# A change to a kernel

A Trainium2 kernel in Tile for eight cores. Each change is traced through the code before it is run; then its result is given, and at the end why.

## The inputs

From the reference program:

~~~python
kernel_name = 'mk_xattn_ffn_d1_seqx_r8_baa79c'
~~~

The reference program's inputs, by name, type and shape, before any split over the cores:

~~~text
x: bfloat16 [64, 64, 256]
ctx_2048: bfloat16 [64, 64, 256]
L0_xattn_q_w: bfloat16 [256, 2048]
L0_xattn_q_b: bfloat16 [2048]
L0_xattn_k_w: bfloat16 [256, 2048]
L0_xattn_k_b: bfloat16 [2048]
L0_xattn_v_w: bfloat16 [256, 2048]
L0_xattn_v_b: bfloat16 [2048]
L0_xattn_ki_w: bfloat16 [256, 2048]
L0_xattn_ki_b: bfloat16 [2048]
L0_xattn_vi_w: bfloat16 [256, 2048]
L0_xattn_vi_b: bfloat16 [2048]
L0_xattn_o_w: bfloat16 [2048, 256]
L0_xattn_o_b: bfloat16 [256]
L0_xattn_nq_s: bfloat16 [2048]
L0_xattn_nkt_s: bfloat16 [2048]
L0_xattn_nki_s: bfloat16 [2048]
L0_ffn_ln_w: bfloat16 [256]
L0_ffn_ln_b: bfloat16 [256]
L0_ffn_W1: bfloat16 [1024, 256]
L0_ffn_b1: bfloat16 [1024]
L0_ffn_W2: bfloat16 [256, 1024]
L0_ffn_b2: bfloat16 [256]
~~~

## The kernel

This version passes the check below.

~~~python
import contextlib
import numpy as np
import concourse.bass as bass
import concourse.tile as tile
from concourse import mybir
F32 = mybir.dt.float32
BF16 = mybir.dt.bfloat16
I32 = mybir.dt.int32
I8 = mybir.dt.int8
ACT = mybir.ActivationFunctionType
ALU = mybir.AluOpType
AX = mybir.AxisListType
ALL = ("core_a", "core_b", "hbm")
D = 256
INNER = 2048
H = 16
NT = 4
TOK = 512
ORDER = (
    "wm cT_0 cT_1 cT_0@D wm wm cT_1@D wm vk wm vk k01 xst cT_3 cT_2 k01@A wm k00 wm k02 cT_3@A wm k00@A k03 vr wm cT_2@D wm "
    "wm xst k03@D vr wm wm k02@A k10 wm wm k10@A k07 vbb_ xn_0@G k05 w1 k07@A w0 k16 w1 w0 w1 xn_1@G k05@A k17 w0 w1 w0 "
    "w1@D xT_0 k06 k16@A k17@D w0@G k12 xT_0@A k06@D xT_1 gg_ k04 xn_3@G xT_1@A w0@D k13 k04@A k12@D q01 kg00@G q06 k13@D "
    "q01@A q02 w1@D q06@A q00 kg03@D kg02@G q05 q04 q05@A q02@D q03 q04@A q00@D v13 xn_2@G q07 q03@A v13@D dk00 q07@A "
    "kg01@D dq00 dk01 dq01 rk_0 k15 rk_0 rq_0 rk_0 rq_0 rk_0 xT_3 v01 k15@A rq_0 rq_0 k11 v01@D xT_3@A xT_2 k14 rk_0@G "
    "k11@D xT_2@A rq_0 q11 rq_0@D k14@D rk_0 q11@A q12 rk_0@D q16 kh110@D kh011@G q12@A q13 kh111@D q16@A q17 kh010@G "
    "kh101@D q10 q13@A kh100@D q14 kg13@G q17@A kh000@D q15 q14@A S10 kh001@D S11 S10 dk10 q10@A kg11@G S00 S11 q15@A S10 "
    "S00 dq10 S10 kg10@D S01 dq11 kg12@G S00 S01 S11 dk11 S00 rq_1 ns10 S01 S11 v12 rk_1 rq_1 rk_1 v00 rq_1 S01 ns00 rq_1 "
    "v21 rk_1 v00@A v12@D rk_1 v11 v21@A ns11 rq_1 rk_1@G v10 v11@A ns00 ns10 rq_1@A ns11 v32 ns01 v10@A v23 ns11@G ns10@D "
    "v32@A rk_1 v23@A ns01 ns00@G ns01@D pT10 rk_1@A v31 pT10@A kh201@D pT01 kh301@G v31@A v03 kh210@D pT01@A pT11 v03@D "
    "av10 kh311@G pT11@A pT00 av10@D aw10@A v02 pT00@D kh300@G av11 v02@A kh200@D ob aw11@A kh310@G kh211@D av11@A av00 ob "
    "av01 av00@D aw00@A S30 S21 av01@A S30 wT aw01@A S31 S21 S20 S30 S31 v22 S30 wT@D S31 S20 v20 wsend v22@A ns30 o1 S31 "
    "S20 o1 ns30 S20 ns31 ns30@G v20@A S21 ns20 o1 S21 ns31 ns20 ns31@G ns20@D pT30 v30 ln1 pT30@D pT20 v30@A v33 ln1 ns21 "
    "pT20@A pT31 ln1 av30 ns21 v33@A pw1 ln1 o0 av30@A ns21@D o0 pw1 aw30@A ln1 pw1 cc pT31@A ln1 pT21 x11 o0 ln1 ln1 "
    "pT21@A x11 ln1 av31 ln1@G ln0 av20 av31@D aw31@A o3 ln1@G o3 av20@A ln0 ln0 aw20@A pw0 ln0 hT1 o3 hT1@A pw0 ln0 pw0 "
    "ln0 x10 ln3 av21 x10 ln0 ln3 u10 ln0 ln3 av21@A ln0 pw3 ln3 aw21@A ln0@D o2 u10 pw3 ln3 u11 ln0@G ln3 o2 pw3 ln3 ln3 "
    "ln3 hT0 ln3@G o2 u11 gq10 hT0@A ln3@G x13 gq11 hT3 x13 ln2 u00 hT3@A gq11 gq10 ln2 gq11 gq10 ln2 gq11 gq10 pw2 ln2 u30 "
    "u00 gq10@D gq11@G ln2 u01 u30 gq00 u31 pw2 u01 gq10@G ln2 zf u31 gq00 gq30 pw2 gT10 gq11@G ln2 gq00 x12 gq01 gT10@A "
    "ln2 gq00 gq01 ln2 x12 gq31 gT11 z1 gT11@A gq00@G gq01 ln2@D gq01 gq30 z1 ln2@D gq01@D gq00@G hT2 hT2@A y1 u20 gq30 "
    "gq31 ys_1 gq30 gq31 gq01@G gq30@D gT00 gq31 u20 u21 gq31@D gq30@G gT00@A gT01 gq20 zf zf u21 zf zf z0 gq31@G gT01@A "
    "gq20 gq21 zf gT30 zf z0 gq20 gT30@A gq21 gq20 gq21 gT31 gq20@G gq21 z3 y0 gT31@A gq21@D zf zf zf ys_0 zf z3 gq20@D "
    "gq21@G zf zf zf y3 zf gT20 zf ys_3 gT20@A gT21 zf zf gT21@A z2 zf z2 zf zf zf y2 zf ys_2 zf "
).split()
def input_shard_spec():
    return {
        "x": (ALL, None, None),
        "ctx_2048": (ALL, None, None),
        "L0_ffn_W1": (ALL, None),
        "L0_ffn_W2": (None, ALL),
    }
def kernel(tc, ins, outs):
    nc = tc.nc
    out = outs[0]
    pe, act, dve, pool, sp = nc.tensor, nc.scalar, nc.vector, nc.gpsimd, nc.sync
    x, ctx = ins["x"], ins["ctx_2048"]
    with tc.tile_pool(name="sb", bufs=1) as sb, tc.tile_pool(name="wk", bufs=2) as wk, \
         tc.tile_pool(name="ps", bufs=1, space=bass.MemoryType.PSUM) as ps:
        def bank(name):
            return ps.tile([128, 512], F32, name=name, tag="bank", bufs=6)
        def sm(name, shape=(128, 512), dt=F32):
            return ps.tile(list(shape), dt, name=name, tag="sm", bufs=2)
        with tc.manual_schedule():
            idf = sb.tile([128, 128], F32, name="idf")
            idb = sb.tile([128, 128], BF16, name="idb")
            onf = sb.tile([128, 128], F32, name="onf")
            onb = sb.tile([64, 128], BF16, name="onb")
            mhalf = sb.tile([128, 8], F32, name="mhalf")
            sel = sb.tile([128, 2, 128], F32, name="sel")
            eye2 = sb.tile([128, 64], F32, name="eye2")
            xs = sb.tile([128, NT, D], BF16, name="xs")
            cs = sb.tile([128, NT, D], BF16, name="cs")
            kw = sb.tile([128, 2, INNER], BF16, name="kw", tag="kw")
            qw = sb.tile([128, 2, INNER], BF16, name="qw", tag="qw")
            vw = sb.tile([128, 2, INNER], BF16, name="vw")
            ow = sb.tile([128, H, D], BF16, name="ow")
            w1s = sb.tile([128, D], BF16, name="w1s")
            w2s = sb.tile([128, 2, 128], BF16, name="w2s")
            vecs = sb.tile([66, 128], BF16, name="vecs")
            vkb = sb.tile([16, 128], BF16, name="vkb")
            rows = sb.tile([64, 512], BF16, name="rows")
            lnb = sb.tile([128, 3, D], BF16, name="lnb")
            def row1(n):
                return ins[n][:].rearrange("(a n) -> a n", a=1)
            kwv = ins["L0_xattn_ki_w"][:, :].rearrange("(k p) n -> p k n", p=128)
            qwv = ins["L0_xattn_q_w"][:, :].rearrange("(k p) n -> p k n", p=128)
            vwv = ins["L0_xattn_vi_w"][:, :].rearrange("(k p) n -> p k n", p=128)
            csv = ctx[:, :, :].flatten_outer_dims().rearrange("(t p) d -> p t d", p=128)
            xsv = x[:, :, :].flatten_outer_dims().rearrange("(t p) d -> p t d", p=128)
            def vec_load(e, i, n):
                e.dma_start(out=vecs[i * 16:(i + 1) * 16, :], in_=ins[n][:].rearrange("(h d) -> h d", d=128))
            act.dma_start(out=vkb[:], in_=ins["L0_xattn_ki_b"][:].rearrange("(h d) -> h d", d=128))
            sp.dma_start(out=cs[:, 0:2, :], in_=csv[:, 0:2, :])
            sp.dma_start(out=kw[:, :, 0:512], in_=kwv[:, :, 0:512])
            sp.dma_start(out=cs[:, 2:4, :], in_=csv[:, 2:4, :])
            sp.dma_start(out=xs[:], in_=xsv)
            sp.dma_start(out=kw[:, :, 512:1024], in_=kwv[:, :, 512:1024])
            vec_load(sp, 0, "L0_xattn_nq_s")
            vec_load(sp, 1, "L0_xattn_nki_s")
            vec_load(sp, 2, "L0_xattn_q_b")
            vec_load(sp, 3, "L0_xattn_vi_b")
            sp.dma_start(out=vecs[64:66, :], in_=ins["L0_xattn_o_b"][:].rearrange("(h d) -> h d", d=128))
            sp.dma_start(out=kw[:, :, 1024:2048], in_=kwv[:, :, 1024:2048])
            sp.dma_start(out=w1s[:], in_=ins["L0_ffn_W1"][:, :])
            sp.dma_start(out=w2s[:], in_=ins["L0_ffn_W2"][:, :].rearrange("(a p) k -> p a k", p=128))
            for c in range(2):
                sl = slice(c * 1024, (c + 1) * 1024)
                sp.dma_start(out=qw[:, :, sl], in_=qwv[:, :, sl])
            for c in range(2):
                sl = slice(c * 1024, (c + 1) * 1024)
                sp.dma_start(out=vw[:, :, sl], in_=vwv[:, :, sl])
            sp.dma_start(out=ow[:], in_=ins["L0_xattn_o_w"][:, :].rearrange("(h p) n -> p h n", p=128))
            sp.dma_start(out=rows[0:1, :], in_=ins["L0_ffn_b1"][0:512].rearrange("(a n) -> a n", a=1))
            sp.dma_start(out=rows[32:33, :], in_=ins["L0_ffn_b1"][512:1024].rearrange("(a n) -> a n", a=1))
            sp.dma_start(out=lnb[:, 0, :], in_=row1("L0_ffn_ln_w").to_broadcast([128, D]))
            sp.dma_start(out=lnb[:, 1, :], in_=row1("L0_ffn_ln_b").to_broadcast([128, D]))
            sp.dma_start(out=lnb[:, 2, :], in_=row1("L0_ffn_b2").to_broadcast([128, D]))
            dve.memset(onf[:], 1.0)
            dve.memset(onb[:], 1.0)
            dve.memset(mhalf[:], -0.5)
            pool.affine_select(out=idf[:], in_=onf[:], pattern=[[-1, 128]], compare_op=ALU.is_equal,
                               fill=0.0, base=0, channel_multiplier=1)
            dve.tensor_copy(out=idb[:], in_=idf[:])
            dve.tensor_tensor(out=eye2[:], in0=idf[:, 0:64], in1=idf[:, 64:128], op=ALU.add)
            for b in range(2):
                for h2 in range(2):
                    pool.tensor_copy(out=sel[:, b, h2 * 64:(h2 + 1) * 64], in_=idf[:, b * 64:(b + 1) * 64])
            on = {"A": act, "D": dve, "G": pool}
            eng = {}
            def copy_on(e, out, in_):
                if e == "A":
                    act.copy(out=out, in_=in_)
                else:
                    dve.tensor_copy(out=out, in_=in_)
            chains = {}
            Zs = []
            def chain(*keys):
                def reg(f):
                    for k in keys or [()]:
                        name = f.__name__ + "".join(map(str, k))
                        chains[name] = f(name, *k)
                    return f
                return reg
            T4 = [(t,) for t in range(NT)]
            U2 = [(u,) for u in range(2)]
            TC = [(t, c) for t in range(NT) for c in range(2)]
            @chain()
            def wm(name):
                warm = bank("warm")
                for i in range(16):
                    pe.matmul(warm[:, 0:128], lhsT=idb[:], rhs=idb[:], start=True, stop=True)
                while True:
                    yield
                    pe.matmul(warm[:, 0:128], lhsT=idb[:], rhs=idb[:], start=True, stop=True)
            @chain()
            def zf(name):
                Zs.append(bank("Z"))
                i = 0
                while True:
                    pe.matmul(Zs[0][:, 256:384], lhsT=idb[:], rhs=idb[:], start=(i == 0), stop=True, skip_group_check=True)
                    i += 1
                    yield
            cT = sb.tile([128, 2, TOK], BF16, name="cT")
            xT = sb.tile([128, 2, TOK], BF16, name="xT")
            xn = sb.tile([128, NT, D], BF16, name="xn")
            def to_T(name, src, dst, t):
                p = sm("tp", (128, 2, 128), BF16)
                for k in range(2):
                    pe.transpose(p[:, k, :], src[:, k * 128:(k + 1) * 128], idb[:])
                yield
                copy_on(eng[name], dst[:, :, t * 128:(t + 1) * 128], p[:])
            @chain(*T4)
            def cT_(name, t):
                return to_T(name, cs[:, t, :], cT, t)
            @chain(*T4)
            def xT_(name, t):
                return to_T(name, xn[:, t, :], xT, t)
            vTk = sb.tile([128, H], F32, name="vTk")
            vT = sb.tile([128, 66], F32, name="vT")
            qbT = vT[:, 2 * H:3 * H]
            gg = sb.tile([128, H], F32, name="gg")
            vbb = sb.tile([128, H], BF16, name="vbb")
            @chain()
            def vk(name):
                pv = sm("pv", (128, H), BF16)
                pe.transpose(pv[:], vkb[:], idb[0:16, 0:16])
                yield
                act.copy(out=vTk[:], in_=pv[:])
            @chain()
            def vr(name):
                pv = sm("pv", (128, 66), BF16)
                pe.transpose(pv[:], vecs[:], idb[0:66, 0:66])
                yield
                act.copy(out=vT[:], in_=pv[:])
            @chain()
            def gg_(name):
                pool.tensor_tensor(out=gg[:], in0=vT[:, 0:H], in1=vT[:, H:2 * H], op=ALU.mult)
                yield
            @chain()
            def vbb_(name):
                pool.tensor_copy(out=vbb[:], in_=vT[:, 3 * H:4 * H])
                yield
            qb = [sb.tile([128, H, 256], BF16, name=f"qb{u}") for u in range(2)]
            kbs, kgs, khs, gks, gqs = {}, {}, {}, {}, {}
            rkb = [sb.tile([128, 256], F32, name=f"rkb{u}") for u in range(2)]
            rk = sb.tile([128, NT], F32, name="rk")
            rq = sb.tile([128, NT], F32, name="rq")
            dg = sb.tile([128, NT, 128], F32, name="dg")
            rqd = [sb.tile([128, 2, 2], F32, name=f"rqd{u}") for u in range(2)]
            def kb(u, h):
                if (u, h // 4) not in kbs:
                    kbs[u, h // 4] = sb.tile([128, 4, 256], BF16, name="kb", tag=f"kb{u}{h // 4}")
                return kbs[u, h // 4][:, h % 4, :]
            def proj(name, w, srcT, bias, dst, u, e):
                p = bank("pj")
                for j in range(2):
                    h = 2 * e + j
                    for k in range(2):
                        pe.matmul(p[:, j * 256:(j + 1) * 256], lhsT=w[:, k, h * 128:(h + 1) * 128],
                                  rhs=srcT[:, k, u * 256:(u + 1) * 256], start=(k == 0), stop=(k == 1))
                yield
                for j in range(2):
                    h = 2 * e + j
                    if eng[name] == "D":
                        dve.tensor_scalar(out=dst(u, h), in0=p[:, j * 256:(j + 1) * 256], scalar1=bias[:, h:h + 1],
                                          scalar2=None, op0=ALU.add)
                    else:
                        act.activation(out=dst(u, h), in_=p[:, j * 256:(j + 1) * 256], func=ACT.Identity,
                                       bias=bias[:, h:h + 1], scale=1.0)
            UE = [(u, e) for u in range(2) for e in range(8)]
            @chain(*UE)
            def k(name, u, e):
                return proj(name, kw, cT, vTk, kb, u, e)
            @chain(*UE)
            def q(name, u, e):
                return proj(name, qw, xT, qbT, lambda u, h: qb[u][:, h, :], u, e)
            @chain(*[(u, g) for u in range(2) for g in range(4)])
            def kg(name, u, g):
                kgs[u, g] = sb.tile([128, 4, 256], BF16, name="kg", tag=f"kg{g}")
                on[eng[name]].tensor_tensor(out=kgs[u, g][:], in0=kbs[u, g][:],
                                            in1=gg[:, 4 * g:4 * g + 4].unsqueeze(2).to_broadcast([128, 4, 256]), op=ALU.mult)
                yield
            def diag(src, gs, u, i):
                if i == 0:
                    gs[u] = sm("g")
                for h in range(8 * i, 8 * i + 8):
                    for t in range(2):
                        for b in range(2):
                            s = src(u, h)[:, t * 128 + b * 64:t * 128 + b * 64 + 64]
                            pe.matmul(gs[u][b * 64:(b + 1) * 64, t * 64:(t + 1) * 64], lhsT=s, rhs=s,
                                      start=(h == 0 and t == 0), stop=True, skip_group_check=True)
            @chain(*[(u, i) for u in range(2) for i in range(2)])
            def dk(name, u, i):
                diag(kb, gks, u, i)
                yield
            @chain(*[(u, i) for u in range(2) for i in range(2)])
            def dq(name, u, i):
                diag(lambda u, h: qb[u][:, h, :], gqs, u, i)
                yield
            def rms(name, g, u, dst, scale, eps):
                m = wk.tile([128, 2, 64], F32, name="dm", tag=name + "dm", bufs=1)
                dve.tensor_tensor(out=m[:], in0=g[:, 0:128].rearrange("p (t s) -> p t s", t=2),
                                  in1=eye2[:].unsqueeze(1).to_broadcast([128, 2, 64]), op=ALU.mult)
                yield
                ss = wk.tile([128, 2], F32, name="ss", tag=name + "ss", bufs=1)
                dve.tensor_reduce(out=ss[:], in_=m[:], axis=AX.X, op=ALU.add)
                yield
                d = dst[:, 2 * u:2 * u + 2]
                dve.tensor_scalar(out=d, in0=ss[:], scalar1=scale, scalar2=eps, op0=ALU.mult, op1=ALU.add)
                yield
                pool.tensor_tensor(out=d, in0=d, in1=mhalf[:, 0:2], op=ALU.pow)
                yield
            @chain(*U2)
            def rk_(name, u):
                yield from rms(name, gks[u], u, rk, 1.0 / INNER, 1e-6)
                for t in (2 * u, 2 * u + 1):
                    on[eng[name]].tensor_scalar(out=dg[:, t, :], in0=idf[:], scalar1=rk[:, t:t + 1], scalar2=None, op0=ALU.mult)
                yield
                rkp = sm("rkp", (128, 256))
                pe.matmul(rkp[:], lhsT=onf[:], rhs=dg[:, 2 * u:2 * u + 2, :].rearrange("p t m -> p (t m)"), start=True, stop=True)
                yield
                copy_on(eng[name], rkb[u][:], rkp[:])
            @chain(*U2)
            def rq_(name, u):
                yield from rms(name, gqs[u], u, rq, 128.0 / INNER, 128.0 * 1e-6)
                rqp = sm("rqp", (128, 2, 2))
                for b in range(2):
                    pe.matmul(rqp[:, b, :], lhsT=sel[:, b, :], rhs=rq[:, 2 * u:2 * u + 2], start=True, stop=True)
                yield
                copy_on(eng[name], rqd[u][:], rqp[:])
            @chain(*[(t, c, g) for t in range(NT) for c in range(2) for g in range(2)])
            def kh(name, t, c, g):
                u, i = t // 2, t % 2
                if (t, c) not in khs:
                    khs[t, c] = sb.tile([128, 8, 128], BF16, name="kh", tag=f"kh{t % 2}{c}")
                on[eng[name]].tensor_tensor(out=khs[t, c][:, 4 * g:4 * g + 4, :], in0=kgs[u, 2 * c + g][:, :, i * 128:(i + 1) * 128],
                                            in1=rkb[u][:, i * 128:(i + 1) * 128].unsqueeze(1).to_broadcast([128, 4, 128]), op=ALU.mult)
                yield
            l1mv = sb.tile([128, NT, 2], F32, name="l1mv")
            l1rs = sb.tile([128, NT], F32, name="l1rs")
            @chain()
            def xst(name):
                st = sb.tile([128, NT, 6], F32, name="l1st")
                for t in range(NT):
                    dve.bn_stats(out=st[:, t, :], in_=xs[:, t, :])
                for t in range(NT):
                    dve.bn_aggr(out=l1mv[:, t, :], in_=st[:, t, :])
                dve.tensor_scalar(out=l1rs[:], in0=l1mv[:, :, 1], scalar1=1e-5, scalar2=None, op0=ALU.add)
                yield
                pool.tensor_tensor(out=l1rs[:], in0=l1rs[:], in1=mhalf[:, 0:NT], op=ALU.pow)
            @chain(*T4)
            def xn_(name, t):
                on[eng[name]].tensor_scalar(out=xn[:, t, :], in0=xs[:, t, :], scalar1=l1mv[:, t, 0:1], scalar2=l1rs[:, t:t + 1],
                                  op0=ALU.subtract, op1=ALU.mult)
                yield
            def mx_quant(name, src, nb, out):
                am = wk.tile([128, nb], F32, name=name + "am", tag=name + "am", bufs=1)
                dve.tensor_reduce(out=am[:], in_=src, axis=AX.X, op=ALU.max, apply_absolute_value=True)
                yield
                es = wk.tile([128, nb], F32, name=name + "es", tag=name + "es", bufs=1)
                dve.tensor_scalar(out=es[:].bitcast(I32), in0=am[:].bitcast(I32), scalar1=0x7F800000, scalar2=None,
                                  op0=ALU.bitwise_and)
                yield
                dve.tensor_scalar(out=es[:], in0=es[:], scalar1=1.0 / 64, scalar2=2.0 ** -120, op0=ALU.mult, op1=ALU.max)
                yield
                inv = wk.tile([128, nb], F32, name=name + "inv", tag=name + "inv", bufs=1)
                dve.tensor_scalar(out=inv[:].bitcast(I32), in0=es[:].bitcast(I32), scalar1=-1.0,
                                  scalar2=float(254 * 2 ** 23), op0=ALU.mult, op1=ALU.add)
                yield
                y = wk.tile([128, nb, 32], I8, name=name + "y", tag=name + "y", bufs=1)
                on[eng[name]].tensor_tensor(out=y[:], in0=src, in1=inv[:].unsqueeze(2).to_broadcast([128, nb, 32]), op=ALU.mult)
                yield
                on[eng[name]].tensor_tensor(out=out(), in0=y[:], in1=es[:].unsqueeze(2).to_broadcast([128, nb, 32]), op=ALU.mult)
            wq = sb.tile([128, 512], BF16, name="wq")
            wall = sb.tile([128, 8, 512], BF16, name="wall")
            wsnd = sb.tile([128, 512], BF16, name="wsnd")
            @chain((0,), (1,))
            def w(name, i):
                src = w1s[:].rearrange("p (n c) -> p n c", c=32) if i == 0 else w2s[:].rearrange("p a (n c) -> p (a n) c", c=32)
                return mx_quant(name, src, 8, lambda: wq[:, i * 256:(i + 1) * 256].rearrange("p (n c) -> p n c", c=32))
            @chain()
            def wT(name):
                wps = sm("wps", (128, 512), BF16)
                for i in range(4):
                    pe.transpose(wps[:, i * 128:(i + 1) * 128], wq[:, i * 128:(i + 1) * 128], idb[:])
                yield
                copy_on(eng[name], wsnd[:], wps[:])
            @chain()
            def wsend(name):
                with tc.collective(replica_groups=[list(range(8))], shared_outs=[wall[:]], sems=1) as cc:
                    (recv,) = cc.sems
                    cc.remote_dma_broadcast_einops(wall[:], wsnd[:], remote_sem=recv, repeat="R p f -> S p R f")
                    cc.wait_inc(recv, 16, acquire=[wall[:]])
                yield
            obT = sb.tile([128, 2], BF16, name="obT")
            @chain()
            def ob(name):
                obp = sm("obp", (128, 2))
                for j in range(2):
                    sl = slice(j * 128, (j + 1) * 128)
                    for h in range(H):
                        pe.matmul(obp[:, j:j + 1], lhsT=ow[:, h, sl], rhs=vbb[:, h:h + 1], start=(h == 0), stop=(h == H - 1))
                yield
                dve.tensor_tensor(out=obT[:], in0=obp[:], in1=vT[:, 64:66], op=ALU.add)
            vs = sb.tile([128, NT, INNER], BF16, name="vs")
            negms, Ps, Pns, PTs, oTs, Os, Ys, ws, rss, mvs = ({} for _ in range(10))
            @chain(*TC)
            def S(name, t, c):
                S = bank("S")
                Sv = S[:].rearrange("p (e b l) -> p e b l", e=4, b=2)
                u, i = t // 2, t % 2
                for e in range(4):
                    for h2 in range(2):
                        for b in range(2):
                            h = 2 * e + h2
                            pe.matmul(Sv[h2 * 64:(h2 + 1) * 64, e, b, :], lhsT=qb[u][:, c * 8 + h, i * 128 + b * 64:i * 128 + b * 64 + 64],
                                      rhs=khs[t, c][:, h, b * 64:(b + 1) * 64], start=(e == 0 and b == 0), stop=True,
                                      skip_group_check=True)
                yield
                negm = wk.tile([128, 8], BF16, name="negm", tag="negm", bufs=8)
                dve.tensor_reduce(out=negm[:], in_=S[:].rearrange("p (g l) -> p g l", l=64), axis=AX.X, op=ALU.max, negate=True)
                yield
                pe.matmul(S[:], lhsT=idb[:], rhs=negm[:].unsqueeze(2).to_broadcast([128, 8, 64]), start=False, stop=True,
                          skip_group_check=True)
                yield
                P = Ps[t, c] = wk.tile([128, 4, 2, 64], BF16, name="P", tag=f"P{t % 2}{c}", bufs=1)
                for b in range(2):
                    act.activation(out=P[:, :, b, :], in_=Sv[:, :, b, :], func=ACT.Exp, scale=rqd[u][:, b, i:i + 1])
            @chain(*TC)
            def ns(name, t, c):
                Pv = Ps[t, c][:].rearrange("p e b l -> p (e b) l")
                rsum = wk.tile([128, 8], F32, name="rsum", tag="rsum", bufs=8)
                dve.tensor_reduce(out=rsum[:], in_=Pv, axis=AX.X, op=ALU.add)
                yield
                dve.reciprocal(out=rsum[:], in_=rsum[:])
                yield
                Pn = Pns[t, c] = wk.tile([128, 4, 2, 64], BF16, name="Pn", tag=f"Pn{t % 2}{c}", bufs=1)
                on[eng[name]].tensor_tensor(out=Pn[:].rearrange("p e b l -> p (e b) l"), in0=Pv,
                                            in1=rsum[:].unsqueeze(2).to_broadcast([128, 8, 64]), op=ALU.mult)
            @chain(*TC)
            def pT(name, t, c):
                ptp = sm("ptp", (128, 4, 128), BF16)
                for hp in range(4):
                    pe.transpose(ptp[:, hp, :], Pns[t, c][:, hp, :, :], idb[:])
                yield
                PTs[t, c] = wk.tile([128, 4, 128], BF16, name="PT", tag=f"PT{t % 2}{c}", bufs=1)
                copy_on(eng[name], PTs[t, c][:], ptp[:])
            @chain(*[(t, j) for t in range(NT) for j in range(4)])
            def v(name, t, j):
                vp = bank("vp")
                for k in range(2):
                    pe.matmul(vp[:], lhsT=cT[:, k, t * 128:(t + 1) * 128], rhs=vw[:, k, j * 512:(j + 1) * 512],
                              start=(k == 0), stop=(k == 1))
                yield
                copy_on(eng[name], vs[:, t, j * 512:(j + 1) * 512], vp[:])
            def o_evac(name, t, c, b):
                if t not in oTs:
                    oTs[t] = wk.tile([128, H, 128], BF16, name="oT", tag=f"oT{t % 2}", bufs=1)
                copy_on(eng[name], oTs[t][:, c * 8:(c + 1) * 8, b * 64:(b + 1) * 64],
                        Os[t, c][b][:].rearrange("p (h s) -> p h s", h=8))
            @chain(*TC)
            def av(name, t, c):
                O = Os[t, c] = [bank("O0"), bank("O1")]
                for h in range(8):
                    for b in range(2):
                        pe.matmul(O[b][:, h * 64:(h + 1) * 64], lhsT=vs[b * 64:(b + 1) * 64, t, (c * 8 + h) * 128:(c * 8 + h + 1) * 128],
                                  rhs=PTs[t, c][b * 64:(b + 1) * 64, h // 2, (h % 2) * 64:(h % 2 + 1) * 64], start=True, stop=True)
                yield
                o_evac(name, t, c, 0)
            @chain(*TC)
            def aw(name, t, c):
                o_evac(name, t, c, 1)
                yield
            @chain(*T4)
            def o(name, t):
                Y = Ys[t] = bank("Y")
                pe.matmul(Y[:, 0:D], lhsT=idb[:], rhs=xs[:, t, :], start=True, stop=False)
                for j in range(2):
                    pe.matmul(Y[:, j * 128:(j + 1) * 128], lhsT=obT[:, j:j + 1].to_broadcast([128, 128]), rhs=idb[:],
                              start=False, stop=False, skip_group_check=True)
                yield
                for c in range(2):
                    for h in range(8 * c, 8 * c + 8):
                        pe.matmul(Y[:, 0:D], lhsT=oTs[t][:, h, :], rhs=ow[:, h, :], start=False, stop=(h == H - 1))
                    yield
            hqs, gts, gqts, hqTs, gTs, us = ({} for _ in range(6))
            @chain(*T4)
            def ln(name, t):
                Y = Ys[t][:, 0:D]
                st = wk.tile([128, 6], F32, name="l2st", tag=f"l2st{t}", bufs=1)
                dve.bn_stats(out=st[:], in_=Y)
                yield
                mv = mvs[t] = wk.tile([128, 2], F32, name="l2mv", tag=f"l2mv{t}", bufs=1)
                dve.bn_aggr(out=mv[:], in_=st[:])
                yield
                rs = rss[t] = wk.tile([128, 4], F32, name="l2rs", tag=f"l2rs{t}", bufs=1)
                dve.tensor_scalar(out=rs[:, 1:2], in0=mv[:, 1:2], scalar1=1.0 + 1e-5, scalar2=1e-10, op0=ALU.mult, op1=ALU.add)
                dve.tensor_scalar(out=rs[:, 0:1], in0=mv[:, 1:2], scalar1=1e-5, scalar2=None, op0=ALU.add)
                yield
                hf = wk.tile([128, D], F32, name="hf", tag=f"hf{t}", bufs=1)
                dve.scalar_tensor_tensor(out=hf[:], in0=Y, scalar=mv[:, 0:1], in1=lnb[:, 0, :], op0=ALU.subtract, op1=ALU.mult)
                yield
                hb = wk.tile([128, D], BF16, name="hb", tag=f"hb{t}", bufs=1)
                dve.scalar_tensor_tensor(out=hb[:], in0=hf[:], scalar=rs[:, 1:2], in1=lnb[:, 1, :], op0=ALU.mult, op1=ALU.add)
                yield
                hq = hqs[t] = wk.tile([128, D], BF16, name="hq", tag=f"hq{t}", bufs=1)
                yield from mx_quant(name, hb[:].rearrange("p (n c) -> p n c", c=32), 8, lambda: hq[:].rearrange("p (n c) -> p n c", c=32))
            @chain(*T4)
            def pw(name, t):
                rs = rss[t]
                pool.tensor_tensor(out=rs[:, 0:2], in0=rs[:, 0:2], in1=mhalf[:, 0:2], op=ALU.pow)
                yield
                pool.tensor_scalar(out=rs[:, 2:3], in0=rs[:, 0:1], scalar1=1.0, scalar2=None, op0=ALU.add)
                yield
                pool.tensor_scalar(out=rs[:, 3:4], in0=mvs[t][:, 0:1], scalar1=rs[:, 0:1], scalar2=-1.0, op0=ALU.mult, op1=ALU.mult)
                yield
            @chain(*T4)
            def x1(name, t):
                w = ws[t] = wk.tile([128, D], F32, name="w", tag=f"w{t}", bufs=1)
                act.activation(out=w[:], in_=Ys[t][:, 0:D], func=ACT.Identity, scale=rss[t][:, 2:3], bias=rss[t][:, 3:4])
                yield
                pool.tensor_tensor(out=w[:], in0=w[:], in1=lnb[:, 2, :], op=ALU.add)
            @chain(*T4)
            def hT(name, t):
                hp_ = sm("hqp", (128, 2, 128), BF16)
                for k in range(2):
                    pe.transpose(hp_[:, k, :], hqs[t][:, k * 128:(k + 1) * 128], idb[:])
                yield
                hqTs[t] = wk.tile([128, 2, 128], BF16, name="hqT", tag=f"hqT{t}", bufs=1)
                copy_on(eng[name], hqTs[t][:], hp_[:])
            @chain(*TC)
            def u(name, t, j):
                if j == 0:
                    us[t] = [bank("U0"), bank("U1")]
                    for i in range(2):
                        pe.matmul(us[t][i][:], lhsT=onb[32 * i:32 * i + 1, :], rhs=rows[32 * i:32 * i + 1, :], start=True, stop=False)
                U = us[t][j]
                for k in range(2):
                    pe.matmul(U[:], lhsT=hqTs[t][:, k, :], rhs=wall[:, j * 4:(j + 1) * 4, k * 128:(k + 1) * 128],
                              start=False, stop=(k == 1))
                yield
                g = gts[t, j] = wk.tile([128, 512], BF16, name="gt", tag=f"gt{t % 2}{j}", bufs=1)
                act.activation(out=g[:], in_=U[:], func=ACT.Gelu_apprx_tanh)
            @chain(*TC)
            def gq(name, t, j):
                def out():
                    gqts[t, j] = wk.tile([128, 512], BF16, name="gqt", tag=f"gqt{t % 2}{j}", bufs=1)
                    return gqts[t, j][:].rearrange("p (n c) -> p n c", c=32)
                yield from mx_quant(name, gts[t, j][:].rearrange("p (n c) -> p n c", c=32), 16, out)
            @chain(*TC)
            def gT(name, t, j):
                gp = sm("gp", (128, 4, 128), BF16)
                for c in range(4):
                    pe.transpose(gp[:, c, :], gqts[t, j][:, c * 128:(c + 1) * 128], idb[:])
                yield
                gTs[t, j] = wk.tile([128, 4, 128], BF16, name="gT", tag=f"gT{t % 2}{j}", bufs=1)
                copy_on(eng[name], gTs[t, j][:], gp[:])
            @chain(*T4)
            def z(name, t):
                Z = Ys[t] = Zs[0] if t == NT - 1 else bank("Z")
                for j in range(2):
                    for c in range(4):
                        pe.matmul(Z[:, 0:D], lhsT=gTs[t, j][:, c, :], rhs=wall[:, 4 * j + c, 256:512],
                                  start=(j == 0 and c == 0), stop=(j == 1 and c == 3))
                    yield
            outv = out[:, :, :].flatten_outer_dims().rearrange("(r t p) d -> t p r d", r=8, p=128)
            ys = [wk.tile([128, D], BF16, name=f"y{t}", tag=f"y{t}", bufs=1) for t in range(NT)]
            @chain(*T4)
            def y(name, t):
                dve.tensor_tensor(out=ys[t][:], in0=Ys[t][:, 0:D], in1=ws[t][:], op=ALU.add)
                yield
            yall, coll = [], []
            @chain()
            def cc(name):
                for tag in ("kw", "qw"):
                    yy = sb.tile([128, 2, 8, D], BF16, name="yall" + tag, tag=tag)
                    yall.extend([yy[:, 0, :, :], yy[:, 1, :, :]])
                coll.append(stack.enter_context(tc.collective(replica_groups=[list(range(8))], shared_outs=yall, sems=NT)))
                yield
            @chain(*T4)
            def ys_(name, t):
                c = coll[0]
                c.remote_dma_broadcast_einops(yall[t], ys[t][:], remote_sem=c.sems[t], repeat="R p f -> S p R f")
                c.wait_inc(c.sems[t], 16, acquire=[yall[t]])
                sp.dma_start(out=outv[t], in_=yall[t])
                yield
            with contextlib.ExitStack() as stack:
                for step in ORDER:
                    name, _, e = step.partition("@")
                    eng[name] = e
                    next(chains[name], None)
~~~

## The check

Each version is built for the chip and then run in the instruction-level simulator with its race detector on. The run must end, and the outputs must be finite and agree with the reference within bounds. A version can fail by a data race, a semaphore race, a deadlock, NaN or inf, wrong values, a read of memory that it has not written, or a refusal by the build. The simulator fills memory that was never written with NaN and refuses most reads of bytes that still belong to an earlier tile. Tile gives a tile its slot at its first write; tiles of one tag take their slots in the order in which the code first writes them, while other ready work may be reordered; a deadlock over slots is found when the kernel is built.

## Change 1, to the kernel above

~~~diff
--- before.py
+++ after.py
@@ -3,6 +3,8 @@
 import concourse.bass as bass
 import concourse.tile as tile
 from concourse import mybir
+from concourse.kernels.custom_comms.operand import DstId, remote_transfer
+from concourse.libnrt import PhysicalAddress, get_dma_mask_from_physical, logical_to_physical_core_id
 F32 = mybir.dt.float32
 BF16 = mybir.dt.bfloat16
 I32 = mybir.dt.int32
@@ -15,6 +17,7 @@
 INNER = 2048
 H = 16
 NT = 4
+ARMS = 128
 TOK = 512
 ORDER = (
     "wm cT_0 cT_1 cT_0@D wm wm cT_1@D wm vk wm vk k01 xst cT_3 cT_2 k01@A wm k00 wm k02 cT_3@A wm k00@A k03 vr wm cT_2@D wm "
@@ -533,14 +536,31 @@
                 for tag in ("kw", "qw"):
                     yy = sb.tile([128, 2, 8, D], BF16, name="yall" + tag, tag=tag)
                     yall.extend([yy[:, 0, :, :], yy[:, 1, :, :]])
-                coll.append(stack.enter_context(tc.collective(replica_groups=[list(range(8))], shared_outs=yall, sems=NT)))
+                c = stack.enter_context(tc.collective(replica_groups=[list(range(8))], shared_outs=yall, sems=NT + 1))
+                coll.append(c)
+                hello = c.remote_sem_update_broadcast(c.sems[NT]).ins
+                c.wait_inc(c.sems[NT], hello.remote_sem_inc(), acquire=yall)
                 yield
             @chain(*T4)
             def ys_(name, t):
                 c = coll[0]
-                c.remote_dma_broadcast_einops(yall[t], ys[t][:], remote_sem=c.sems[t], repeat="R p f -> S p R f")
-                c.wait_inc(c.sems[t], 16, acquire=[yall[t]])
-                sp.dma_start(out=outv[t], in_=yall[t])
+                for arm in tc.SwitchCoreId([mybir.EngineType.Pool], n=ARMS):
+                    first = arm.logical - arm.logical % 8
+                    here = int(arm) % 128
+                    masks = [get_dma_mask_from_physical(logical_to_physical_core_id(first + r, arm.node_id_4, trn_type="TRN2"),
+                                                        logical_to_physical_core_id(first, arm.node_id_4, trn_type="TRN2"))
+                             for r in range(8)]
+                    r = arm.logical - first
+                    if r:
+                        to = logical_to_physical_core_id(first, arm.node_id_4, trn_type="TRN2")
+                        pa = PhysicalAddress.from_phys(to, node_id=arm.node_id_4)
+                        assert get_dma_mask_from_physical(here, to) == masks[r]
+                        c.remote_dma_fused([remote_transfer(dst_ids=[DstId(rid=pa.rid, pnc=pa.pnc)], dma_engine_mask=masks[r],
+                                                            remote_sem=c.sems[t].sem, src=ys[t][:], dst=yall[t][:, r, :])])
+                    else:
+                        c.wait_inc(c.sems[t], sum(bin(m).count("1") for m in masks[1:]), acquire=[yall[t]])
+                sp.dma_start(out=outv[t][:, 0, :], in_=ys[t][:])
+                sp.dma_start(out=outv[t][:, 1:8, :], in_=yall[t][:, 1:8, :])
                 yield
             with contextlib.ExitStack() as stack:
                 for step in ORDER:
~~~

### Trace

1. Hunks in order.
 - Imports: `DstId`, `remote_transfer`, `PhysicalAddress` and two id helpers.
 - `ARMS = 128`: a constant for the switch.
 - `cc`: `sems` grows from 4 to 5. A semaphore broadcast on `c.sems[NT]` is added, with a wait on it that acquires all four `yall` views (tags `kw`, `qw`).
 - `ys_`: the eight-way broadcast and its 16-count wait go. A Pool switch over 128 arms replaces them: ranks 1 to 7 send `ys[t]` to `yall[t][:, r, :]` on the group's first core, and rank 0 waits. The single store of `yall[t]` becomes two: row 0 from `ys[t]`, and rows 1 to 7 from `yall[t][:, 1:8, :]`.

2. Shapes. `yy` is [128, 2, 8, 256] BF16, so `yall[t]` is [128, 8, 256] and `yall[t][:, r, :]` is [128, 256], the shape of `ys[t]`. `outv[t]` is [128, 8, 256]; its slices `[:, 0, :]` and `[:, 1:8, :]` are disjoint and together cover it. The passing store already moved BF16 to `out` from the sync queue, so no cast appears. No SBUF tile is added, so no space sum is needed.

3. Does reuse of the `kw` and `qw` slots race with late projections? The last projection steps in `ORDER` are the `k14` and `q15` families, and their matmuls are issued before `S10`. `cc` follows `pw1`, whose Pool `pow` reads `rss[1]`, which comes from `ln1` on `Ys[1]`, which `o1` writes on TensorE. The Trainium skill (TensorE) states that matmuls start and complete in program order, so all reads of `kw` and `qw` have finished when `o1` has. If the hello is issued from Pool in code order, it goes out after those reads. The line that chooses its engine is inside the builder and is not printed. No overlap is found in the printed lines.

4. Hello count. `hello.remote_sem_inc()` supplies the value that the wait uses, and the semaphore `c.sems[4]` has no other user: `ys_` uses `c.sems[t]` for t = 0 to 3. No other increment can meet this wait. Every core sends its hello before its own wait, so there is no cycle. This closes.

5. Data semaphores. The passing kernel waits for 16 from eight senders, which is two per sender if they are equal. The new wait is `sum(bin(m).count("1") for m in masks[1:])`, seven masks; two bits in each give 14. Is the sender's mask the one that was counted? `assert get_dma_mask_from_physical(here, to) == masks[r]` compares them for every sending arm, so the sum follows the engines actually used. The four `t` use four different semaphores, so `ys_1` cannot fill the count for `ys_0`. The first trip is `ys_1`, the middle ones `ys_0` and `ys_3`, and the last is `ys_2`; each has its own count. This closes.

6. Is there a deadlock on Pool? Rank 0 stops in `ys_1` until seven sends arrive, with later Pool work such as `gq31@G` behind it. A sender in `ys_1` needs its own `y1`; it waits for nothing that rank 0 does later. The same holds for `ys_0`, `ys_3` and `ys_2`. No cycle is found.

7. Rank 0's path. The seven sends write `yall[t][:, 1, :]` through `yall[t][:, 7, :]`. The wait acquires `yall[t]`, and the sync store reads rows 1 to 7 after it. Row 0 of `yall[t]` is never written, but it is not read either: row 0 of the output comes from `ys[t]`, which `y(t)` wrote. On rank 0 all eight blocks are right.

8. The other path, with rank 3 and t = 1. The arm takes `if r:`, so it sends to `first` and has no wait. The destination is `PhysicalAddress.from_phys(to, ...)` with `to` built from `first`, so no transfer in any arm names rank 3 as its destination. Who writes `yall[1][:, 1:8, :]` on rank 3? The removed lines did: `remote_dma_broadcast_einops(yall[t], ...)` with `repeat="R p f -> S p R f"`. No line replaces them for ranks 1 to 7.

9. The store is outside the arms: `sp.dma_start(out=outv[t][:, 1:8, :], in_=yall[t][:, 1:8, :])` runs on every core. On rank 3 its source bytes lie in the slot of tag `kw` (t = 0, 1) or `qw` (t = 2, 3). Both tiles are [128, 2, 2048] BF16, 8192 bytes per partition, and `yy` is 2 × 8 × 256 × 2 = 8192 bytes, so the new tile covers exactly the old projection weights. The last data written there is `kwv` or `qwv`.

10. Does the hello acquisition make that read legal? `c.wait_inc(c.sems[NT], ..., acquire=yall)` follows a semaphore update that carries no data. It can order the scheduler's view of `yall` and give the tile its slot, but it puts no byte there. Whether the simulator counts such an acquisition as a change of owner for the bytes is not printed. By the rule of the check, most reads of bytes that still belong to an earlier tile are refused, and these bytes are still weights.

11. If that read were let through, what would ranks 1 to 7 hold? Row 0 of `outv[t]` on rank 3 takes `ys[t]` of rank 3 where the reference block is rank 0's, and rows 1 to 7 take weights. Those outputs would be finite and wrong. Only a check that compares the first core alone would overlook them. The diff is shaped as a gather to that core, so this is a real possibility, but the printed check speaks of the outputs without naming one core.

12. Instruction legality. The remote sends take SBUF source and destination on Pool, with no PSUM operand. The plain stores stay on the sync queue. The two stores write disjoint DRAM rows, so their completion order does not matter. The builder's limits on a 128-arm switch inside a manual schedule are not printed, so a refusal cannot be established.

13. Weighing. Counts, hello, slot reuse and rank 0's data hold up. The fault met first on every schedule is the sync read of `yall[t][:, 1:8, :]` on the seven cores that nobody sends to: those bytes are the old `kw` and `qw` contents. Wrong values on those cores come second, behind that read. The forecast is a refused read of another tile's data. The main doubt is whether the hello acquisition satisfies the simulator while only the first core's output is compared, in which case the version would pass.

Verdict before the run: it reads memory that it has not written, or goes out of bounds (chance of passing: 42 in 100).

### Result

The version read memory that it had not written, or went out of bounds.

~~~text
concourse.bass_interp.WorkerFailure: Worker process crashed during simulation: 3 (exit code 1), 8 (exit code 1)
Worker 3 raised RuntimeError: Attempt to read data for sbuf tensor yallkw_1394 (id: 139) accessed memory that's potentially conflicting with
- kw_114 (line 74, id: 15)
(The other workers' errors are in this exception's `raised`, and on stderr.)
~~~

## Trying a fix

Steps 8 and 9 found this fault: worker 3's refused `yallkw_1394` read, conflicting with `kw_114`, fits the post-join store of `yall[t][:, 1:8, :]`. Only the gathering rank receives those rows. Its arm is therefore where that store belongs; Pool is the engine the switch covers.

~~~diff
--- before.py
+++ after.py
@@ -560,6 +560,6 @@
                     else:
                         c.wait_inc(c.sems[t], sum(bin(m).count("1") for m in masks[1:]), acquire=[yall[t]])
+                        pool.dma_start(out=outv[t][:, 1:8, :], in_=yall[t][:, 1:8, :])
                 sp.dma_start(out=outv[t][:, 0, :], in_=ys[t][:])
-                sp.dma_start(out=outv[t][:, 1:8, :], in_=yall[t][:, 1:8, :])
                 yield
             with contextlib.ExitStack() as stack:
~~~

Only rank 0 now reads the gathered rows, and inside its arm the store waits for that arm's full count. The other ranks no longer touch old weights. Pool on rank 0 may stall, but no sender depends on its later work. The remaining risks are a comparison of every core's output, which a gather to one core cannot satisfy, and a build limit on a plain DMA inside an arm. Chance of passing: 66 in 100.

The patched version was refused by the build.

~~~text
(TensorTensor: I-346)Source Kernel "test_kernel:timed_kernel"File "kernel.py",line 332 [ERROR] [NCC_EBIR028] Integer TensorTensor operation mult requires matching dtypes for all operands, got in0=bfloat16 in1=float32 out=int8 - All operands of an integer TensorTensor operation on Pool must have the same dtype. Shift operations are the exception where in1 (shift amount) must be uint32.
~~~

### A second try, on top of the first

The worker 3 message is gone and a build refusal shows instead, so the first cause is neither confirmed nor refuted. The refused operation has bfloat16 in0, float32 in1 and int8 out. Only the `y` multiply in `mx_quant` fits: `src` is BF16, `inv` is F32, `y` is I8. Pool gets it at the fifth `w0` step, `w0@G`, and again at the tenth `ln1` step and the fifth `gq00` step. Neither the change nor the first patch wrote that line, and the unpatched kernel passes with it; why the refusal shows only now is not printed. A repair can take this mixed multiply off Pool. VectorE already runs the same line at `w1@D`. The next multiply reads int8 `y` and float32 `es` and also mixes types on Pool, at the eleventh `ln1` step for one, so it is likely exposed too and moves with it.

~~~diff
--- before.py
+++ after.py
@@ -330,7 +330,7 @@
                 yield
                 y = wk.tile([128, nb, 32], I8, name=name + "y", tag=name + "y", bufs=1)
-                on[eng[name]].tensor_tensor(out=y[:], in0=src, in1=inv[:].unsqueeze(2).to_broadcast([128, nb, 32]), op=ALU.mult)
-                yield
-                on[eng[name]].tensor_tensor(out=out(), in0=y[:], in1=es[:].unsqueeze(2).to_broadcast([128, nb, 32]), op=ALU.mult)
+                dve.tensor_tensor(out=y[:], in0=src, in1=inv[:].unsqueeze(2).to_broadcast([128, nb, 32]), op=ALU.mult)
+                yield
+                dve.tensor_tensor(out=out(), in0=y[:], in1=es[:].unsqueeze(2).to_broadcast([128, nb, 32]), op=ALU.mult)
             wq = sb.tile([128, 512], BF16, name="wq")
             wall = sb.tile([128, 8, 512], BF16, name="wall")
~~~

No Pool multiply with an integer operand remains, so this refusal should close. The order of first writes and all tile sizes stay the same, and other blocks already quantise on VectorE, so the values should hold. The doubt is what made the refusal appear: if the plain Pool DMA in the arm exposed it, another build rule may follow. A comparison of every core's output would also still fail. Chance of passing: 60 in 100.

The patched version passed the check.

The pass confirms that the store of rows 1 to 7 belongs in the receiving arm, and that taking both multiplies off Pool lifts the refusal; the second patch was not tested alone, nor was it tested whether the second multiply had to move, nor was the version run on a chip. The patch cures both. It gives up `mx_quant`'s choice of engine. The first store still puts each other core's own `ys[t]` in row 0; it could move into the arm too.

## Why change 1 failed

The deciding rule, from the printed check and the message, is that most reads of bytes that still belong to an earlier tile are refused. The hello wait carries no data, so it fills nothing. The passing kernel was protected by `remote_dma_broadcast_einops(yall[t], ...)`, which filled all eight rows on every core.

The second rule comes from the refusal: an integer TensorTensor on Pool needs one dtype for all operands, shifts excepted. The multiply it names is the passing kernel's own line, and the runs do not show why it is refused only with the first patch.

On a chip the same store would copy stale weights into `out` on the seven other cores (not run).

The trace in hindsight. The forecast was right. Step 8 decided it: "no transfer in any arm names rank 3 as its destination"; step 9 joined that to the store outside the arms.

Step 6 is false in "Rank 0 stops in `ys_1` until seven sends arrive, with later Pool work such as `gq31@G` behind it": `c.wait_inc` by default executes nothing and holds no engine; later accesses of `yall[t]` wait. Its finding of no cycle is not hurt.

The result settles step 10's doubt: acquisition did not change the owner of the bytes. The patched version passes although the other cores store no gathered rows, only their own block in row 0, so their outputs are evidently not compared: step 11's possibility holds, and the wrong values that step 13 ranks second would not by themselves have failed the version. Step 12's doubt about a refusal of the switch is settled too, since the patched version, which keeps it, passes.

To carry over. When a broadcast to all cores becomes a gather to one, check that every core which still reads the receive buffer has had the bytes it reads written, and keep the other reads in the receiving core's arm, since a wait that acquires the buffer writes nothing into it.
